# A change to a kernel

A Trainium2 kernel in Tile. Each change is traced through the code before it is run; then its result is given, and at the end why.

## The inputs

The reference program's inputs, by name, type and shape:

~~~text
x: float32 [128, 128, 256]
adj: int32 [128, 128, 128]
L0_gnn_weight: float32 [3, 256, 256]
L0_gnn_w_ih: float32 [768, 256]
L0_gnn_w_hh: float32 [768, 256]
L0_gnn_b_ih: float32 [768]
L0_gnn_b_hh: float32 [768]
L1_gnn_W: float32 [256, 256]
L1_gnn_a: float32 [1, 512]
~~~

## The kernel

This version passes the check below. Lines that stand in the diff are not repeated here, as marked.

~~~python
from contextlib import ExitStack
import concourse.bass as bass
import concourse.tile as tile
from concourse import mybir
from concourse.masks import make_identity
from concourse._compat import with_exitstack
F32 = mybir.dt.float32
I32 = mybir.dt.int32
AF = mybir.ActivationFunctionType
ALU = mybir.AluOpType
AX = mybir.AxisListType
P = 128
D = 256
C = D // P
G = 4
T = G * P
H = T // 2
NL = 3
EPS = 1e-5
ALPHA = 0.2
BIG = 1e30
@with_exitstack
def preln_gnn_kernel(
    ctx: ExitStack,
    tc: tile.TileContext,
    x: bass.AP,
    adj: bass.AP,
    weight_t: bass.AP,
    w_ih_t: bass.AP,
    w_hh_t: bass.AP,
    b_ih: bass.AP,
    b_hh: bass.AP,
    gat_w: bass.AP,
    gat_w_t: bass.AP,
    gat_a: bass.AP,
    out: bass.AP,
):
    nc = tc.nc
    B = x.shape[0]
    NG = B // G
    const = ctx.enter_context(tc.tile_pool(name="const", bufs=1))
# ... lines 42 to 47 stand in the diff
    def load(g):
        xt = io.tile([P, G, D], F32, tag="xt", name=f"xt_{g}")
        nc.sync.dma_start(xt, x[g * G : (g + 1) * G].rearrange("b t d -> t b d"))
        at = io.tile([P, G, P], I32, tag="at", name=f"at_{g}", bufs=2)
        nc.sync.dma_start(at, adj[g * G : (g + 1) * G].rearrange("b s t -> s b t"))
        return xt, at
    loaded = {0: load(0)}
    setup = ExitStack()
    once = setup.enter_context(tc.tile_pool(name="once", bufs=1))
    ident = const.tile([P, P], F32, name="ident")
    make_identity(nc, ident)
    mhalf = const.tile([P, G], F32, name="mhalf")
    nc.gpsimd.memset(mhalf, -0.5)
    wih = once.tile([P, C, 3 * D], F32, name="wih")
    nc.sync.dma_start(wih, w_ih_t.rearrange("(c p) o -> p c o", p=P))
    wt = once.tile([P, NL, C, D], F32, name="wt")
    nc.sync.dma_start(
        wt.rearrange("p l c d -> p (l c) d"),
        weight_t.rearrange("l (c p) d -> p (l c) d", p=P),
    )
    whh = once.tile([P, C, 3 * D], F32, name="whh")
    nc.sync.dma_start(whh, w_hh_t.rearrange("(c p) o -> p c o", p=P))
    bih = const.tile([P, 3 * C], F32, name="bih")
    nc.sync.dma_start(bih, b_ih)
    bhh = const.tile([P, 3 * C], F32, name="bhh")
    nc.sync.dma_start(bhh, b_hh)
    gw = once.tile([P, C, D], F32, name="gw")
    nc.sync.dma_start(gw, gat_w.rearrange("(c p) f -> p c f", p=P))
    gwt = const.tile([P, C, D], F32, name="gwt")
    nc.sync.dma_start(gwt, gat_w_t.rearrange("(c p) o -> p c o", p=P))
    ga = const.tile([P, 2 * C], F32, name="ga")
    nc.sync.dma_start(ga, gat_a)
    brz = const.tile([P, 2 * C], F32, name="brz")
    nc.vector.tensor_add(brz, bih[:, 0 : 2 * C], bhh[:, 0 : 2 * C])
    nc.vector.tensor_scalar_mul(brz, brz, 0.5)
    bhn = const.tile([P, C], F32, name="bhn")
    nc.vector.tensor_scalar_mul(bhn, bhh[:, 2 * C : 3 * C], 0.5)
    wf = once.tile([P, NL, C, 3 * D], F32, name="wf")
    for l in range(NL):
        for c in range(C):
            for n in range(2):
# ... lines 89 to 100 stand in the diff
    def stationary_sums(w, name):
        s = const.tile([P, 3, 7, P], F32, name=f"s_{name}")
        v = w.rearrange("p k (g o m) -> p k g o m", g=3, o=2)
        eng = nc.gpsimd
        w11, w21 = v[:, 0, :, 0, :], v[:, 0, :, 1, :]
        w12, w22 = v[:, 1, :, 0, :], v[:, 1, :, 1, :]
        eng.tensor_tensor(s[:, :, S1, :], w21, w22, ALU.add)
        eng.tensor_tensor(s[:, :, S2, :], s[:, :, S1, :], w11, ALU.subtract)
        eng.tensor_tensor(s[:, :, S3, :], w11, w21, ALU.subtract)
        eng.tensor_tensor(s[:, :, S4, :], w12, s[:, :, S2, :], ALU.subtract)
        eng.tensor_scalar(s[:, :, N22, :], w22, -1.0, None, ALU.mult)
        nc.scalar.copy(s[:, :, W11, :], w11)
        nc.scalar.copy(s[:, :, W12, :], w12)
        return s
    s_hh = stationary_sums(whh, "hh")
    s_f = [stationary_sums(wf[:, l], f"f{l}") for l in range(NL)]
    zero = once.tile([P, T], F32, name="zero")
    nc.vector.memset(zero, 0.0)
    c1 = ps_sum.tile([P, 2, T], F32, name="c1")
    c2 = ps_sum.tile([P, 2, H], F32, name="c2")
# ... lines 121 to 127 stand in the diff
    for i in range(2):
        pa = gate_bank(f"pa_{i}")
# ... lines 130 to 453 stand in the diff
    import concourse.bacc as bacc
    from concourse.bass_utils import run_bass_kernel_spmd
    def laid(a):
        return np.ascontiguousarray(a)
    arrays = {
        "in_x": laid(x),
        "in_adj": laid(adj),
        "in_weight_t": laid(np.asarray(L0_gnn_weight).transpose(0, 2, 1)),
        "in_w_ih_t": laid(np.asarray(L0_gnn_w_ih).T),
        "in_w_hh_t": laid(np.asarray(L0_gnn_w_hh).T),
        "in_b_ih": laid(np.asarray(L0_gnn_b_ih).reshape(-1, P).T),
        "in_b_hh": laid(np.asarray(L0_gnn_b_hh).reshape(-1, P).T),
        "in_gat_w": laid(L1_gnn_W),
        "in_gat_w_t": laid(np.asarray(L1_gnn_W).T),
        "in_gat_a": laid(np.asarray(L1_gnn_a).reshape(-1, P).T),
    }
    nc = bacc.Bacc("TRN2", target_bir_lowering=False, num_devices=1)
    args = [
        nc.dram_tensor(name, a.shape, mybir.dt.from_np(a.dtype), kind="ExternalInput").ap()
        for name, a in arrays.items()
    ]
    args.append(nc.dram_tensor("out_0", _OUT, F32, kind="ExternalOutput").ap())
    with tile.TileContext(nc) as tc:
        preln_gnn_kernel(tc, *args)
    r = run_bass_kernel_spmd(nc, [arrays], core_ids=[0])
    return r.results[0]["out_0"]
~~~

## The check

Each version is built for the chip and then run in the instruction-level simulator with its race detector on. The run must end, and the outputs must be finite and agree with the reference within bounds. A version can fail by a data race, a semaphore race, a deadlock, NaN or inf, wrong values, a read of memory that it has not written, or a refusal by the build. The simulator fills memory that was never written with NaN and refuses most reads of bytes that still belong to an earlier tile. Tile gives a tile its slot at its first write; tiles of one tag take their slots in the order in which the code first writes them, while other ready work may be reordered; a deadlock over slots is found when the kernel is built. The race detector takes semaphore waits and drains, with what follows from them, as order. Queue order serves between TensorE's matmuls and transposes, except in the row-tile case below; on another engine it does not order a compute instruction's write after an earlier compute instruction's read, whatever the distance. It also counts as data races, when nothing orders them, two engines on one PSUM bank and 32-partition quadrant, reads included; two matmuls from different row tiles of one tiling mode into one bank and quadrant; and two Pool instructions in which different Q7 cores both read or both write the same 16 partitions, the cores being counted from each operand's start partition. A wait on an engine's compute instruction covers its earlier compute instructions. Most reads of SBUF or PSUM bytes last written under another tensor's name are refused, padding included.

## Change 1, to the kernel above

~~~diff
--- before.py
+++ after.py
@@ -42,6 +42,9 @@
     io = ctx.enter_context(tc.tile_pool(name="io", bufs=6))
     ps_sum = ctx.enter_context(tc.tile_pool(name="ps_sum", bufs=1, space=bass.MemoryType.PSUM))
     ps_misc = ctx.enter_context(tc.tile_pool(name="ps_misc", bufs=3, space=bass.MemoryType.PSUM))
+    def on_pe(instruction):
+        tc.keep_in_program_order(instruction)
+    put = on_pe
     def misc_bank(name):
         return ps_misc.tile([P, T], F32, tag="misc", name=name)
     gate_bank = misc_bank
@@ -89,12 +92,14 @@
                 cols = slice(n * 3 * P, (n + 1) * 3 * P)
                 pw = gate_bank(f"pw_{l}_{c}_{n}")
                 for k in range(C):
-                    nc.tensor.matmul(
-                        pw[:, 0 : 3 * P],
-                        wt[:, l, k, c * P : (c + 1) * P],
-                        wih[:, k, cols],
-                        start=(k == 0),
-                        stop=(k == C - 1),
+                    on_pe(
+                        nc.tensor.matmul(
+                            pw[:, 0 : 3 * P],
+                            wt[:, l, k, c * P : (c + 1) * P],
+                            wih[:, k, cols],
+                            start=(k == 0),
+                            stop=(k == C - 1),
+                        )
                     )
                 nc.vector.tensor_copy(wf[:, l, c, cols], pw[:, 0 : 3 * P])
     S1, S2, S3, S4, N22, W11, W12 = range(7)
@@ -121,7 +126,7 @@
     u = ps_sum.tile([P, 2, H], F32, name="u")
     m7 = ps_sum.tile([P, 2, H], F32, name="m7")
     for bank in (c1[:, 0, :], c1[:, 1, :], c2.rearrange("p g t -> p (g t)")):
-        nc.tensor.matmul(bank, ident, zero, start=True, stop=True)
+        on_pe(nc.tensor.matmul(bank, ident, zero, start=True, stop=True))
     ab = once.tile([P, 2, C, P], F32, name="ab")
     nc.gpsimd.memset(ab, 1.0)
     wa = const.tile([P, 2, D], F32, name="wa")
@@ -130,324 +135,479 @@
         for k in range(C):
             col = i * C + k
             nc.vector.tensor_scalar_mul(ab[:, i, k, :], ab[:, i, k, :], ga[:, col : col + 1])
-            nc.tensor.matmul(
-                pa[:, 0:D], ab[:, i, k, :], gw[:, k, :], start=(k == 0), stop=(k == C - 1)
+            on_pe(
+                nc.tensor.matmul(
+                    pa[:, 0:D], ab[:, i, k, :], gw[:, k, :], start=(k == 0), stop=(k == C - 1)
+                )
             )
         nc.vector.tensor_copy(wa[:, i, :], pa[:, 0:D])
     setup.close()
     work = ctx.enter_context(tc.tile_pool(name="work", bufs=2))
     gate = ctx.enter_context(tc.tile_pool(name="gate", bufs=2))
     small = ctx.enter_context(tc.tile_pool(name="small", bufs=4))
-    def norm_scales(src, name):
+    PE, ACT, DVE, DVE2, POOL = "PE", "ACT", "DVE", "DVE2", "POOL"
+    HOP = 0.15
+    class Order:
+        def __init__(self):
+            self.free = dict.fromkeys((PE, ACT, DVE, POOL, "port"), 0.0)
+            self.tasks = []
+        def begin(self, engine, ready):
+            start = max(self.free[DVE if engine == DVE2 else engine], ready + HOP)
+            if engine in (DVE2, POOL):
+                start = max(start, self.free["port"])
+            return start
+        def take(self, engine, length, ready):
+            done = self.begin(engine, ready) + length
+            self.free[DVE if engine == DVE2 else engine] = done
+            if engine in (DVE2, POOL):
+                self.free["port"] = done
+            return done
+        def add(self, rank, generator):
+            task = [rank, generator, next(generator, None)]
+            if task[2] is not None:
+                self.tasks.append(task)
+                self.tasks.sort(key=lambda t: t[0])
+            return task
+        def issue(self, task):
+            done = self.take(*task[2])
+            try:
+                task[2] = task[1].send(done)
+            except StopIteration:
+                task[2] = None
+                self.tasks.remove(task)
+            return done
+        def fill(self, until, close=()):
+            while True:
+                best = None
+                for task in self.tasks:
+                    engine, length, ready = task[2]
+                    if engine == PE:
+                        continue
+                    start = self.begin(engine, ready)
+                    late = start + length > until + 0.1 if engine[:3] in close else start >= until
+                    if not late and (best is None or start < best[0] - 0.05):
+                        best = start, task
+                if best is None:
+                    return
+                self.issue(best[1])
+        def matmuls(self, most):
+            end = self.free[PE] + most
+            while True:
+                for task in self.tasks:
+                    engine, length, ready = task[2]
+                    if engine == PE and ready + HOP <= self.free[PE] + 0.05 and self.free[PE] < end:
+                        self.issue(task)
+                        break
+                else:
+                    return
+        def finish(self, tasks):
+            tasks = [t for t in tasks if t[2] is not None]
+            while tasks:
+                best = None
+                for task in self.tasks:
+                    start = self.begin(task[2][0], task[2][2])
+                    if best is None or start < best[0] - 0.05:
+                        best = start, task
+                self.issue(best[1])
+                tasks = [t for t in tasks if t[2] is not None]
+    order = Order()
+    def norm_scales(src, ready, name):
         st = small.tile([P, G, 6], F32, tag="st", name=f"st_{name}")
         mv = small.tile([P, G, 2], F32, tag="mv", name=f"mv_{name}")
         for k in range(G):
-            nc.vector.bn_stats(st[:, k, :], src[:, k, :])
-            nc.vector.bn_aggr(mv[:, k, :], st[:, k, :])
+            t = yield DVE, 0.31, ready
+            put(nc.vector.bn_stats(st[:, k, :], src[:, k, :]))
+            t = yield DVE, 0.1, t - HOP
+            put(nc.vector.bn_aggr(mv[:, k, :], st[:, k, :]))
+        t = yield DVE, 0.08, t - HOP
         ve = small.tile([P, G], F32, tag="ve", name=f"ve_{name}")
-        nc.vector.tensor_scalar_add(ve, mv[:, :, 1], EPS)
+        put(nc.vector.tensor_scalar_add(ve, mv[:, :, 1], EPS))
+        t = yield POOL, 1.05, t
         rstd = small.tile([P, G], F32, tag="rstd", name=f"rstd_{name}")
-        nc.gpsimd.tensor_tensor(rstd, ve, mhalf, ALU.pow)
+        put(nc.gpsimd.tensor_tensor(rstd, ve, mhalf, ALU.pow))
+        t = yield POOL, 0.2, t - HOP
         nm = small.tile([P, G], F32, tag="nmean", name=f"nmean_{name}")
-        nc.gpsimd.tensor_scalar(nm, mv[:, :, 0], -1.0, None, ALU.mult)
+        put(nc.gpsimd.tensor_scalar(nm, mv[:, :, 0], -1.0, None, ALU.mult))
+        t = yield POOL, 0.2, t - HOP
         nb = small.tile([P, G], F32, tag="nb", name=f"nb_{name}")
-        nc.gpsimd.tensor_tensor(nb, nm, rstd, ALU.mult)
-        return rstd, nb
-    def norm_apply(src, rstd, nb, name):
-        h = work.tile([P, G, D], F32, tag="h", name=f"h_{name}", bufs=5)
+        put(nc.gpsimd.tensor_tensor(nb, nm, rstd, ALU.mult))
+        return rstd, nb, t
+    def norm_apply(src, rstd, nb, ready, name):
+        h = None
         for k in range(G):
-            nc.scalar.activation(
+            t = yield ACT, 0.5, ready
+            if h is None:
+                h = work.tile([P, G, D], F32, tag="h", name=f"h_{name}", bufs=5)
+            put(nc.scalar.activation(
                 h[:, k, :], src[:, k, :], AF.Relu, bias=nb[:, k : k + 1], scale=rstd[:, k : k + 1]
-            )
-        return h
+            ))
+        return h, t
     def columns_tile(tag, name):
         return work.tile(
             [P, C, T], F32, tag=tag, name=f"{tag}_{name}", bufs=6 if tag == "hT" else 2
         )
     T1, D1, T2, T4, T3 = range(5)
-    def moving_sums(X, name, eng):
+    def moving_sums(X, ready, name, eng, engine, scale):
+        yield engine, 0.36 * scale, ready
         t = work.tile([P, 5, H], F32, tag=f"t{name[0]}", name=f"t_{name}")
-        eng.tensor_tensor(t[:, T3, :], X[:, 1, H:T], X[:, 0, H:T], ALU.subtract)
-        eng.tensor_tensor(t[:, T1 : D1 + 1, :], X[:, :, H:T], X[:, :, 0:H], ALU.subtract)
-        eng.tensor_tensor(t[:, T2, :], X[:, 1, H:T], t[:, T1, :], ALU.subtract)
-        eng.tensor_tensor(t[:, T4, :], t[:, D1, :], t[:, T1, :], ALU.subtract)
-        return t
-    def to_columns(h, name):
-        hT = columns_tile("hT", name)
+        put(eng.tensor_tensor(t[:, T3, :], X[:, 1, H:T], X[:, 0, H:T], ALU.subtract))
+        yield engine, 0.62 * scale, ready
+        put(eng.tensor_tensor(t[:, T1 : D1 + 1, :], X[:, :, H:T], X[:, :, 0:H], ALU.subtract))
+        yield engine, 0.36 * scale, ready
+        put(eng.tensor_tensor(t[:, T2, :], X[:, 1, H:T], t[:, T1, :], ALU.subtract))
+        done = yield engine, 0.36 * scale, ready
+        put(eng.tensor_tensor(t[:, T4, :], t[:, D1, :], t[:, T1, :], ALU.subtract))
+        return t, done
+    def to_columns(h, ready, name):
+        hT = None
         for c in range(C):
+            t = yield PE, 0.44, ready
+            if hT is None:
+                hT = columns_tile("hT", name)
             pt = misc_bank(f"pt_{name}_{c}")
             for k in range(G):
-                nc.tensor.transpose(
+                put(nc.tensor.transpose(
                     pt[:, k * P : (k + 1) * P], h[:, k, c * P : (c + 1) * P], ident
-                )
-            if c == 0:
-                nc.scalar.copy(hT[:, c, :], pt)
-            else:
-                nc.vector.tensor_copy(hT[:, c, :], pt)
-        return hT
-    def to_rows(hT, name):
+                ))
+            t = yield ACT, 0.57, t
+            put(nc.scalar.copy(hT[:, c, :], pt))
+        return hT, t
+    def to_rows(hT, ready, name):
         for half in range(G // 2):
+            t = yield PE, 0.44, ready
             pt = misc_bank(f"pr_{name}_{half}").rearrange("p (k d) -> p k d", d=D)
             for k in range(2):
                 for c in range(C):
-                    t = half * 2 + k
-                    nc.tensor.transpose(
-                        pt[:, k, c * P : (c + 1) * P], hT[:, c, t * P : (t + 1) * P], ident
-                    )
-            yield half, pt
-    def aggregate(h, hT, A, name):
-        aT = columns_tile("aT", name)
+                    n = half * 2 + k
+                    put(nc.tensor.transpose(
+                        pt[:, k, c * P : (c + 1) * P], hT[:, c, n * P : (n + 1) * P], ident
+                    ))
+            yield half, pt, t
+    def rows(s, ready, name):
+        parts = to_rows(s.hT, ready, name)
+        op = next(parts)
+        h = None
+        while True:
+            done = yield op
+            half, pt, t = parts.send(done)
+            t = yield ACT, 0.57, t
+            if h is None:
+                h = work.tile([P, G, D], F32, tag="h", name=f"h_{name}", bufs=5)
+            put(nc.scalar.copy(h[:, half * 2 : half * 2 + 2, :], pt))
+            op = next(parts, None)
+            if op is None:
+                return h, t
+    def hidden_sums(s, ready, name):
+        s.tH, s.tH_ready = yield from moving_sums(s.hT, ready, f"h_{name}", nc.gpsimd, POOL, 2.0)
+    def inputs(s, ready):
+        name = f"{s.g}_{s.l}"
+        s.hidden = order.add(1, hidden_sums(s, ready, name))
+        if s.l:
+            s.h, ready = yield from rows(s, ready, name)
+        aT = None
         for c in range(C):
+            t = yield PE, 0.9, ready
+            if aT is None:
+                aT = columns_tile("aT", name)
             pa = misc_bank(f"pa_{name}_{c}")
             for k in range(G):
-                nc.tensor.matmul(
+                put(nc.tensor.matmul(
                     pa[:, k * P : (k + 1) * P],
-                    h[:, k, c * P : (c + 1) * P],
-                    A[:, k, :],
+                    s.h[:, k, c * P : (c + 1) * P],
+                    s.A[:, k, :],
                     start=True,
                     stop=True,
-                )
-            if c == 0:
-                nc.scalar.copy(aT[:, c, :], pa)
-            else:
-                nc.vector.tensor_copy(aT[:, c, :], pa)
-        tH = moving_sums(hT, f"h_{name}", nc.gpsimd)
-        tA = moving_sums(aT, f"a_{name}", nc.vector)
-        return aT, tH, tA
-    def gru_step(l, hT, aT, tH, tA, name):
+                ))
+            t = yield ACT, 0.57, t
+            put(nc.scalar.copy(aT[:, c, :], pa))
+        s.aT = aT
+        s.tA, s.operands_ready = yield from moving_sums(aT, t, f"a_{name}", nc.vector, DVE2, 1.0)
+    def candidate(s, r, hn, v, ready):
+        for o in (1, 0):
+            s.v_ready[o] = yield DVE2, 0.62, ready[o]
+            put(nc.vector.scalar_tensor_tensor(
+                v[:, o, :], r[:, o, :], 1.0, hn[:, o, :], ALU.add, ALU.mult
+            ))
+    def state(s, v, z, d, ready):
+        old, new = s.hT, columns_tile("hT", f"{s.g}_{s.l}")
+        t = [0.0, 0.0]
+        for o in (1, 0):
+            n = v[:, o, :]
+            t[o] = yield ACT, 0.66, ready[o]
+            put(nc.scalar.activation(
+                n, n, AF.Tanh, bias=bih[:, 2 * C + o : 2 * C + o + 1], scale=1.0
+            ))
+            t[o] = yield POOL, 1.25, t[o]
+            put(nc.gpsimd.tensor_tensor(d[:, o, :], old[:, o, :], n, ALU.subtract))
+        for o in (1, 0):
+            n = v[:, o, :]
+            t[o] = yield DVE2, 0.62, t[o]
+            put(nc.vector.scalar_tensor_tensor(
+                d[:, o, :], z[:, o, :], 1.0, d[:, o, :], ALU.add, ALU.mult
+            ))
+            t[o] = yield DVE2, 0.62, t[o] - HOP
+            put(nc.vector.scalar_tensor_tensor(new[:, o, :], d[:, o, :], 0.5, n, ALU.mult, ALU.add))
+        s.hT = new
+        s.l += 1
+        if s.l < NL:
+            s.task = order.add(1, inputs(s, t[0]))
+        else:
+            order.add(2, epilogue(s, t[0]))
+    def gru_step(s, last):
+        name = f"{s.g}_{s.l}"
+        l, hT, aT, tH, tA = s.l, s.hT, s.aT, s.tH, s.tA
         def half(X, c, n):
             return X[:, c, n * H : (n + 1) * H]
         hid, given = (s_hh, hT, tH), (s_f[l], aT, tA)
-        def blocks(gates, pre, m):
-            def pair(to, weight, raw, sums, first=False):
-                for q, (gate_no, ends) in enumerate(gates):
-                    for i, (S, X, t) in enumerate(ends):
-                        nc.tensor.matmul(
-                            to(q), S[:, gate_no, weight, :], half(X, *raw) if raw else t[:, sums, :],
-                            start=first and q == 0 and i == 0, stop=(i == len(ends) - 1),
-                            skip_group_check=True,
-                        )
-            pair(lambda q: u[:, q, :], W11, (0, 0), None, first=True)
-            nc.scalar.copy(c1[:, :, 0:H], u)
-            pair(lambda q: m7[:, q, :], S3, None, T3, first=True)
-            pair(lambda q: u[:, q, :], S2, None, T2)
-            nc.scalar.copy(c2, u)
-            nc.vector.tensor_copy(m, m7)
-            yield
-            pair(lambda q: c1[:, q, 0:H], W12, (1, 0), None)
-            pair(lambda q: u[:, q, :], S1, None, T1)
-            nc.scalar.copy(c1[:, :, H:T], u)
-            nc.vector.tensor_tensor(pre[:, :, 1, :], u, m, ALU.add)
-            pair(lambda q: c2[:, q, :], N22, None, T4)
-            nc.vector.tensor_tensor(pre[:, :, 0, :], c2, m, ALU.add)
-            pair(lambda q: c1[:, q, H:T], S4, (1, 1), None)
-        def sums(pre, q, o):
-            return pre[:, q, :, :].rearrange("p n t -> p (n t)") if o else c1[:, q, :]
-        pre = gate.tile([P, 2, 2, H], F32, tag="pre", name=f"pre_{name}", bufs=1)
-        m = gate.tile([P, 2, H], F32, tag="m", name=f"m_{name}", bufs=1)
-        yield from blocks([(0, (hid, given)), (1, (hid, given))], pre, m)
+        def product(gates, to, weight, raw, sums, ready=0.0, first=False, close=()):
+            for q, (gate_no, ends) in enumerate(gates):
+                for i, (S, X, t) in enumerate(ends):
+                    put(nc.tensor.matmul(
+                        to(q), S[:, gate_no, weight, :], half(X, *raw) if raw else t[:, sums, :],
+                        start=first and q == 0 and i == 0, stop=(i == len(ends) - 1),
+                        skip_group_check=True,
+                    ))
+            done = order.take(PE, 1.3, ready)
+            order.fill(done, close)
+            order.matmuls(1.0)
+            return done
+        def blocks(no, gates):
+            m = gate.tile([P, 2, H], F32, tag="m", name=f"m_{name}_{no}")
+            c22 = gate.tile([P, 2, H], F32, tag="c22", name=f"c22_{name}_{no}")
+            done = product(gates, lambda q: u[:, q, :], W11, (0, 0), None, banks["u"], True, (ACT,))
+            t = order.take(ACT, 0.57, max(done, banks["c1"]))
+            put(nc.scalar.copy(c1[:, :, 0:H], u))
+            done = product(gates, lambda q: m7[:, q, :], S3, None, T3, 0.0, True, (ACT,))
+            tm = order.take(ACT, 0.57, done)
+            put(nc.scalar.copy(m, m7))
+            done = product(gates, lambda q: u[:, q, :], S2, None, T2, t, False, (DVE,))
+            t = order.take(DVE, 0.62, max(done, tm, banks["c2"]))
+            put(nc.vector.tensor_tensor(c2, u, m, ALU.add))
+            product(gates, lambda q: c1[:, q, 0:H], W12, (1, 0), None)
+            done = product(gates, lambda q: u[:, q, :], S1, None, T1, t, False, (ACT,))
+            t = order.take(ACT, 0.57, done)
+            put(nc.scalar.copy(c1[:, :, H:T], u))
+            order.fill(t, (DVE,))
+            tc22 = banks["u"] = order.take(DVE, 0.62, t)
+            put(nc.vector.tensor_tensor(c22, u, m, ALU.add))
+            done = product(gates, lambda q: c2[:, q, :], N22, None, T4, 0.0, False, (ACT, DVE))
+            yield c22, tc22, done
+            done = product(
+                gates, lambda q: c1[:, q, H:T], S4, (1, 1), None, t, False, (ACT, DVE)
+            )
+            yield c22, tc22, done
+        phase = blocks(0, [(0, (hid, given)), (2, (hid,))])
+        c22, t22, done = next(phase)
         r = gate.tile([P, C, T], F32, tag="r", name=f"r_{name}", bufs=1)
+        hn = gate.tile([P, C, T], F32, tag="hn", name=f"hn_{name}", bufs=1)
+        v = gate.tile([P, C, T], F32, tag="v", name=f"v_{name}")
+        def reset(o, cols, src, length, ready):
+            t = order.take(ACT, length, ready)
+            put(nc.scalar.activation(
+                r[:, o, cols], src, AF.Tanh, bias=brz[:, o : o + 1], scale=0.5
+            ))
+            return t
+        def state_half(o, cols, src, length, ready):
+            t = order.take(DVE, length, ready)
+            put(nc.vector.tensor_scalar(
+                hn[:, o, cols], src, bhh[:, 2 * C + o : 2 * C + o + 1], 0.5, ALU.add, ALU.mult
+            ))
+            return t
+        low, high, full = slice(0, H), slice(H, T), slice(0, T)
+        reset(1, low, c2[:, 0, :], 0.38, done)
+        tb = reset(1, high, c22[:, 0, :], 0.38, t22)
+        banks["c2"] = state_half(1, low, c2[:, 1, :], 0.38, done)
+        ta = state_half(1, high, c22[:, 1, :], 0.38, t22)
+        _, _, done = next(phase)
+        t = reset(0, full, c1[:, 0, :], 0.64, done)
+        banks["c1"] = max(t, state_half(0, full, c1[:, 1, :], 0.64, done))
+        s.v_ready = [0.0, 0.0]
+        half_task = order.add(0, candidate(s, r, hn, v, (banks["c1"], max(ta, tb))))
+        phase = blocks(1, [(1, (hid, given)), (2, (given,))])
+        c22, t22, done = next(phase)
+        order.finish([half_task])
+        order.finish([last])
         z = gate.tile([P, C, T], F32, tag="z", name=f"z_{name}", bufs=1)
-        for o in (0, 1):
-            for q, to in ((0, r), (1, z)):
-                nc.scalar.activation(
-                    to[:, o, :], sums(pre, q, o),
-                    AF.Tanh, bias=brz[:, q * C + o : q * C + o + 1], scale=0.5,
-                )
-        yield
-        pre = gate.tile([P, 2, 2, H], F32, tag="pre2", name=f"pre2_{name}", bufs=1)
-        m = gate.tile([P, 2, H], F32, tag="m2", name=f"m2_{name}", bufs=1)
-        yield from blocks([(2, (hid,)), (2, (given,))], pre, m)
-        hn = gate.tile([P, C, T], F32, tag="hn", name=f"hn_{name}", bufs=1)
-        new = columns_tile("hT", name)
-        for o in range(C):
-            nc.scalar.activation(
-                hn[:, o, :], sums(pre, 0, o), AF.Identity, bias=bhn[:, o : o + 1], scale=0.5
-            )
-            v = gate.tile([P, T], F32, tag="v", name=f"v_{name}_{o}")
-            nc.vector.scalar_tensor_tensor(v, r[:, o, :], 1.0, hn[:, o, :], ALU.add, ALU.mult)
-            nc.vector.tensor_add(v, v, sums(pre, 1, o))
-            n = v
-            nc.scalar.activation(
-                n, v, AF.Tanh, bias=bih[:, 2 * C + o : 2 * C + o + 1], scale=1.0
-            )
-            d = gate.tile([P, T], F32, tag="d", name=f"d_{name}_{o}")
-            nc.gpsimd.tensor_tensor(d, hT[:, o, :], n, ALU.subtract)
-            nc.vector.scalar_tensor_tensor(d, z[:, o, :], 1.0, d, ALU.add, ALU.mult)
-            nc.vector.scalar_tensor_tensor(new[:, o, :], d, 0.5, n, ALU.mult, ALU.add)
-        yield
-        return new
+        d = gate.tile([P, C, T], F32, tag="d", name=f"d_{name}", bufs=1)
+        def update(o, cols, src, length, ready):
+            t = order.take(ACT, length, ready)
+            put(nc.scalar.activation(
+                z[:, o, cols], src, AF.Tanh, bias=brz[:, C + o : C + o + 1], scale=0.5
+            ))
+            return t
+        def add_half(o, cols, src, length, ready):
+            t = order.take(DVE, length, max(ready, s.v_ready[o]))
+            put(nc.vector.tensor_tensor(v[:, o, cols], v[:, o, cols], src, ALU.add))
+            return t
+        tz = update(1, low, c2[:, 0, :], 0.38, done)
+        banks["c2"] = max(tz, add_half(1, low, c2[:, 1, :], 0.38, done))
+        update(1, high, c22[:, 0, :], 0.38, t22)
+        tv = add_half(1, high, c22[:, 1, :], 0.38, t22)
+        _, _, done = next(phase)
+        t0 = add_half(0, full, c1[:, 1, :], 0.62, done)
+        t = update(0, full, c1[:, 0, :], 0.64, done)
+        banks["c1"] = max(t, t0)
+        return order.add(0, state(s, v, z, d, (t0, tv)))
+    banks = dict.fromkeys(("u", "c1", "c2"), 0.0)
     class Group:
         def __init__(self, g):
-            self.g = g
+            self.g, self.l = g, 0
             self.xt, self.at = loaded.pop(g) if g in loaded else load(g)
-    def prologue(s):
+    def prologue(s, ready):
         g = s.g
+        t = yield DVE, 0.36, ready
         s.A = work.tile([P, G, P], F32, tag="A", name=f"A_{g}", bufs=4)
-        nc.vector.tensor_scalar(s.A, s.at, 0.0, None, ALU.not_equal)
-        rstd, nb = norm_scales(s.xt, f"a{g}")
-        yield
-        s.h = norm_apply(s.xt, rstd, nb, f"a{g}")
-        yield
-        s.hT = to_columns(s.h, f"a{g}")
-        s.ready = True
-    def inputs(s, l):
-        g = s.g
-        if l:
-            s.h = work.tile([P, G, D], F32, tag="h", name=f"h_{g}_{l}", bufs=5)
-            for half, pt in to_rows(s.hT, f"{g}_{l}"):
-                rows = slice(half * 2, half * 2 + 2)
-                if half == 0:
-                    nc.scalar.copy(s.h[:, rows, :], pt)
-                else:
-                    nc.vector.tensor_copy(s.h[:, rows, :], pt)
-        yield
-        s.operands = aggregate(s.h, s.hT, s.A, f"{g}_{l}")
-    def step(s, l):
-        s.hT = yield from gru_step(l, s.hT, *s.operands, f"{s.g}_{l}")
-    def epilogue(s):
+        put(nc.vector.tensor_scalar(s.A, s.at, 0.0, None, ALU.not_equal))
+        rstd, nb, t = yield from norm_scales(s.xt, ready, f"a{g}")
+        s.h, t = yield from norm_apply(s.xt, rstd, nb, t, f"a{g}")
+        s.hT, s.hT_ready = yield from to_columns(s.h, t, f"a{g}")
+    def epilogue(s, ready):
         g = s.g
         x1 = s.xt
-        for half, pt in to_rows(s.hT, f"{g}_o"):
-            rows = slice(half * 2, half * 2 + 2)
-            nc.vector.tensor_add(x1[:, rows, :], x1[:, rows, :], pt)
-        off = work.tile([P, G, P], F32, tag="off", name=f"off_{g}", bufs=1)
-        nc.gpsimd.tensor_scalar(off, s.A, -1.0, BIG, ALU.add, ALU.mult)
-        rstd, nb = norm_scales(x1, f"b{g}")
-        yield
-        h = norm_apply(x1, rstd, nb, f"b{g}")
-        yield
+        parts = to_rows(s.hT, ready, f"{g}_o")
+        op = next(parts)
+        while op is not None:
+            done = yield op
+            half, pt, t = parts.send(done)
+            t = yield DVE, 0.62, t
+            n = slice(half * 2, half * 2 + 2)
+            put(nc.vector.tensor_add(x1[:, n, :], x1[:, n, :], pt))
+            op = next(parts, None)
+        rstd, nb, t = yield from norm_scales(x1, t - HOP, f"b{g}")
+        h, t = yield from norm_apply(x1, rstd, nb, t, f"b{g}")
         v = small.tile([P, 2, G], F32, tag="s", name=f"s_{g}")
         for i in (1, 0):
             for k in range(G):
+                t = yield DVE2, 0.47, t
                 junk = work.tile([P, D], F32, tag="junk", name=f"junk_{g}_{k}_{i}", bufs=1)
-                nc.vector.scalar_tensor_tensor(
+                put(nc.vector.scalar_tensor_tensor(
                     junk, h[:, k, :], 1.0, wa[:, i, :], ALU.mult, ALU.mult,
                     accum_out=v[:, i, k : k + 1],
-                )
-        yield
+                ))
+        t = yield PE, 0.44, t
         p2 = misc_bank(f"ps2_{g}")
         for k in range(G):
-            nc.tensor.transpose(
+            put(nc.tensor.transpose(
                 p2[:, k * P : (k + 1) * P], v[:, 1, k : k + 1].to_broadcast([P, P]), ident
-            )
-        e = work.tile([P, G, P], F32, tag="e", name=f"e_{g}")
+            ))
+        ready = t
+        e = None
         for k in range(G):
-            nc.scalar.activation(
+            t = yield ACT, 0.3, ready
+            if e is None:
+                e = work.tile([P, G, P], F32, tag="e", name=f"e_{g}")
+            put(nc.scalar.activation(
                 e[:, k, :], p2[:, k * P : (k + 1) * P], AF.Identity,
                 bias=v[:, 0, k : k + 1], scale=1.0,
-            )
-        yield
+            ))
         le = e
-        nc.vector.scalar_tensor_tensor(le, e, ALPHA, e, ALU.mult, ALU.max)
-        nc.gpsimd.tensor_tensor(le, le, off, ALU.add)
-        yield
+        t = yield DVE2, 0.62, t
+        put(nc.vector.scalar_tensor_tensor(le, e, ALPHA, e, ALU.mult, ALU.max))
+        off_ready = yield POOL, 0.6, ready
+        off = work.tile([P, G, P], F32, tag="off", name=f"off_{g}", bufs=1)
+        put(nc.gpsimd.tensor_scalar(off, s.A, -1.0, BIG, ALU.add, ALU.mult))
+        t = yield POOL, 1.25, max(t, off_ready)
+        put(nc.gpsimd.tensor_tensor(le, le, off, ALU.add))
+        t = yield DVE, 0.62, t
         nm = small.tile([P, G], F32, tag="nm", name=f"nm_{g}")
-        nc.vector.tensor_reduce(nm, le, AX.X, ALU.max, negate=True)
+        put(nc.vector.tensor_reduce(nm, le, AX.X, ALU.max, negate=True))
         pr = le
+        ready = t
         total = small.tile([P, G], F32, tag="total", name=f"total_{g}")
         for k in range(G):
-            nc.scalar.activation(
+            t = yield ACT, 0.5, ready
+            put(nc.scalar.activation(
                 pr[:, k, :], le[:, k, :], AF.Exp, bias=nm[:, k : k + 1], scale=1.0,
                 accum_out=total[:, k : k + 1],
-            )
-        yield
-        inv = small.tile([P, G], F32, tag="inv", name=f"inv_{g}")
-        nc.vector.reciprocal(inv, total)
-        rs = small.tile([P, G], F32, tag="rs", name=f"rs_{g}")
-        nc.vector.scalar_tensor_tensor(rs, nm, BIG / 10, inv, ALU.is_lt, ALU.mult)
+            ))
+        ready = t
+        t = yield PE, 0.44, ready
         pp = misc_bank(f"pp_{g}")
         for k in range(G):
-            nc.tensor.transpose(pp[:, k * P : (k + 1) * P], pr[:, k, :], ident)
+            put(nc.tensor.transpose(pp[:, k * P : (k + 1) * P], pr[:, k, :], ident))
+        t = yield ACT, 0.57, t
         prT = work.tile([P, G, P], F32, tag="prT", name=f"prT_{g}")
-        nc.scalar.copy(prT.rearrange("p k s -> p (k s)"), pp)
-        yield
-        hs = work.tile([P, C, T], F32, tag="hs", name=f"hs_{g}")
+        put(nc.scalar.copy(prT.rearrange("p k s -> p (k s)"), pp))
+        yield DVE, 0.1, ready
+        inv = small.tile([P, G], F32, tag="inv", name=f"inv_{g}")
+        put(nc.vector.reciprocal(inv, total))
+        yield DVE, 0.1, ready
+        rs = small.tile([P, G], F32, tag="rs", name=f"rs_{g}")
+        put(nc.vector.scalar_tensor_tensor(rs, nm, BIG / 10, inv, ALU.is_lt, ALU.mult))
+        ready = t
+        hs = None
         for c in range(C):
+            t = yield PE, 0.9, ready
+            if hs is None:
+                hs = work.tile([P, C, T], F32, tag="hs", name=f"hs_{g}")
             pq = misc_bank(f"pq_{g}_{c}")
             for k in range(G):
-                nc.tensor.matmul(
+                put(nc.tensor.matmul(
                     pq[:, k * P : (k + 1) * P],
                     h[:, k, c * P : (c + 1) * P],
                     prT[:, k, :],
                     start=True,
                     stop=True,
-                )
-            if c == 0:
-                nc.scalar.copy(hs[:, c, :], pq)
-            else:
-                nc.vector.tensor_copy(hs[:, c, :], pq)
-        yield
+                ))
+            t = yield ACT, 0.57, t
+            put(nc.scalar.copy(hs[:, c, :], pq))
+        ready = t
         for half in range(G // 2):
+            t = yield PE, 1.73, ready
             po = misc_bank(f"po_{g}_{half}").rearrange("p (k d) -> p k d", d=D)
             for j in range(2):
                 k = half * 2 + j
                 for c in range(C):
-                    nc.tensor.matmul(
+                    put(nc.tensor.matmul(
                         po[:, j, :], hs[:, c, k * P : (k + 1) * P], gwt[:, c, :],
                         start=(c == 0), stop=(c == C - 1),
-                    )
+                    ))
             for j in range(2):
                 k = half * 2 + j
-                nc.vector.scalar_tensor_tensor(
+                t2 = yield DVE, 0.4, t
+                put(nc.vector.scalar_tensor_tensor(
                     x1[:, k, :], po[:, j, :], rs[:, k : k + 1], x1[:, k, :], ALU.mult, ALU.add
-                )
+                ))
         nc.sync.dma_start(out[g * G : (g + 1) * G].rearrange("b t d -> t b d"), x1)
     pending = list(range(NG))
     waiting = []
-    before, after = [], []
-    def light():
-        for queue in (after, before):
-            if queue and next(queue[0], "end") == "end":
-                queue.pop(0)
     def admit():
         if pending:
             s = Group(pending.pop(0))
+            s.prologue = order.add(3, prologue(s, order.free[PE] + 8.0 if s.g > 1 else 0.0))
             waiting.append(s)
-            before.append(prologue(s))
     def enter():
         if not waiting:
             return None
         s = waiting.pop(0)
-        while not getattr(s, "ready", False):
-            if next(before[0], "end") == "end":
-                before.pop(0)
-        s.l = 0
+        order.finish([s.prologue])
+        s.task = order.add(1, inputs(s, s.hT_ready))
+        s.state = s.task
         admit()
         return s
     admit()
     admit()
     lanes = [enter(), None]
-    made = [inputs(lanes[0], 0), None]
+    last = lanes[0].task
     turn = 0
     while lanes[0] or lanes[1]:
         me, other = turn % 2, (turn + 1) % 2
         turn += 1
         if lanes[other] is None:
             lanes[other] = enter()
-            made[other] = inputs(lanes[other], 0) if lanes[other] else None
         s = lanes[me]
         if s is None:
             continue
-        for _ in made[me]:
-            pass
-        quarters = step(s, s.l)
-        for q in range(4):
-            next(quarters)
-            if q in (1, 2) and made[other]:
-                next(made[other], None)
-            light()
-        next(quarters, None)
-        s.l += 1
-        if s.l < NL:
-            made[me] = inputs(s, s.l)
-        else:
-            after.append(epilogue(s))
-            lanes[me] = made[me] = None
-    while after:
-        for queue in list(after):
-            if next(queue, "end") == "end":
-                after.remove(queue)
+        order.finish([s.state])
+        order.finish([s.task, s.hidden])
+        at = max(s.operands_ready, s.tH_ready) - 1.3
+        order.free[PE] = max(order.free[PE], at)
+        final = s.l == NL - 1
+        last = s.state = gru_step(s, last)
+        if final:
+            lanes[me] = None
+    while order.tasks:
+        order.finish(list(order.tasks))
 _OUT = (128, 128, 256)
 def kernel(x, adj, L0_gnn_weight, L0_gnn_w_ih, L0_gnn_w_hh, L0_gnn_b_ih, L0_gnn_b_hh, L1_gnn_W, L1_gnn_a):
     import numpy as np
~~~

### Trace

1. The hunks, in order.
 - Hunk 1 adds `on_pe` and `put`, both calling `tc.keep_in_program_order`.
 - Hunk 2 wraps the `wf` matmuls (misc banks, `wf`).
 - Hunk 3 wraps the three `ident`/`zero` matmuls (c1, c2 banks).
 - Hunk 4 adds the `Order` list scheduler and turns the norms, transposes, sums, prologue, inputs, state and epilogue into generators. `gru_step` is rewritten: tags `m`, `c22`, `r`, `hn`, `v`, `z`, `d` replace `pre`, `pre2`, `m2`. `off` moves later in the epilogue. The driver loop now works on `order`. Pool sizes kept: xt 6, at 2, h 5, hT 6, A 4.

2. PSUM count. c1 is [P,2,512] F32, two banks; c2, u and m7 take one each; misc takes three. That is 8 of 8, unchanged.

3. Is the accumulation in `blocks` still right? `u` gets W11 with `start=first and q == 0 and i == 0`, which clears its bank; the q=1 first matmul finds clear bits and overwrites. S2 then S1 add to it. c2 becomes u+m by VectorE, then N22 adds. The Trainium skill says VectorE writes leave the bits alone, so the bits of c2 must be set: the `ident`/`zero` matmuls with `start=True` wrote all three banks and no later start touches c1 or c2. The old result was (u after S2)+N22·T4+m for the low half and (u after S1)+m for the high half; the new c2 and c22 hold the same two sums. Values agree.

4. Operands. `tensor_tensor(c2, u, m, ALU.add)` has u in PSUM and m in SBUF: one PSUM input, legal. `add_half` reads v in SBUF and c2, c1 or c22: again at most one PSUM input. GpSimd takes `old`, `n`, `le`, `off`, all SBUF. `state_half` computes (src+bhh)*0.5, equal to the former 0.5*src+bhn. Legal.

5. Gate space. With T*4 = 2 KiB: before, pre 4, m 2, r 4, z 4, pre2 4, m2 2, hn 4, v 4, d 4 = 32 KiB. After, m 4, c22 4, r 4, hn 4, v 8, z 4, d 4 = 32 KiB. No growth.

6. Generator protocol. `to_rows` yields an operation, receives `done`, and returns `half, pt, t` from that `send`; the callers then take `next(parts, None)`. `inputs` sets `s.hidden` during its first `next`, before anyone reads it. `state` sets `s.task` before it ends, and `order.finish([last])` ran before that group steps again. No unset name is met.

7. The slots under kept order need trips by hand. `at` (2 slots): `enter` finishes the prologue of g before admitting g+2, so the read of at_g precedes the load of at_{g+2}; closed by `order.finish([s.prologue])`. hT (6): `new` is first written after both subtracts that read `old` are issued; two lanes, two waiting groups and up to two epilogues make 6, with each new tile replacing its own old one. That fits.

8. Tag A, 4 slots: `s.A = work.tile([P, G, P], F32, tag="A", name=f"A_{g}", bufs=4)`. Its last reader is now `put(nc.gpsimd.tensor_scalar(off, s.A, -1.0, BIG, ...))`. Previously `off` came before the epilogue's first yield; now it follows the four `e` activations and `le`. Can A_4 be written in program order before off_0?
 - Turn 0: g0 and g1 are in lanes; g2 and g3 are admitted. During turns 0 to 4, A_0 to A_3 are written: four slots full.
 - Turn 4: lane 0 runs g0 with l=2, `final`, so `lanes[0] = None`; its `state` task is pending.
 - Turn 5: `lanes[other]` is None, so `enter()` takes g2 and `admit()` adds prologue(g4), ready at `order.free[PE] + 8.0`. Call that PE time T. off_0 has not been issued: the epilogue of g0 does not even exist until `state` ends.

9. Times in turn 5 by the model's own lengths. State of g0: tanh, subtract and four DVE2 operations, about T+5 or T+6. Epilogue: two `to_rows` halves and adds, about 2; four bn_stats/bn_aggr pairs and `ve`, about 1.8; POOL 1.05+0.2+0.2, about 1.6; four norm activations, about 2.2; eight DVE2 operations of 0.47 plus HOP, about 5; PE 0.44; four `e` of 0.3; `le`. Then off_0, near T+20 even without contention. A_4 is a DVE task of 0.36 ready at T+8.15.

10. Could rank 3 hold A_4 back that long? `fill` picks the earliest start, and rank only decides within 0.05. A_4's start is max(free DVE, T+8.15), so every other DVE task is at best a tie; it loses only to tasks already ready. DVE waits for POOL and ACT inside the norm chain, and DVE2 also waits on "port", so gaps exist well before T+20. The 14 products of a turn span 18.2, so the fills cover this stretch. A_4 therefore comes before off_0. The same holds for bn_stats of g4, and rstd_a4 on POOL falls near T+12, also ahead of off_0.

11. Does that close a cycle? A_4 needs a slot; A_0, A_1, A_2 and A_3 all still have their `off` reads ahead. A_4 on VectorE waits for off_0 on GpSimd. Every compute instruction is passed to `put`, so off_0 stays behind rstd_a4 on its queue; rstd_a4 reads `ve_a4`, written on VectorE after A_4. Engine queues of these two are strict FIFO by the Trainium skill. So A_4 waits for off_0, off_0 for rstd_a4, rstd_a4 for ve_a4, ve_a4 for A_4. If the kept order is global, the cycle is shorter still. The body of `keep_in_program_order` is not printed; its name promises at least order per engine.

12. Remaining tags, briefly. h (5): epilogue tiles of g0 and g1, waiting g4 and g5 and one `rows` tile can reach five; tight, met later than step 8. xt (6): the load of g6 comes at turn 11, long after the output of g0. `junk` and `off` with one slot are used by one epilogue at a time or nearly so.

13. Weighing. Arithmetic, banks and operands hold. The slot cycle on tag A appears at the first admission after a lane ends, on the fixed schedule the code computes, and is met when the kernel is built. The step that leaves doubt is the hand estimate of T+8 against T+20, a wide margin. The forecast is a deadlock over the slots of A.

Verdict before the run: it deadlocks (chance of passing: 22 in 100).

### Result

The version deadlocked.

~~~text
DeadlockException: Deadlock detected!
Tile xt_6_1982 (needed by I-1983, InstDMACopy from kernel.py::53) is waiting for a slot of tag 'xt' of pool 'io' (bufs=6); all of that tag's slots are held by xt_0_67, xt_1_217, xt_2_282, xt_3_319, xt_4_983, xt_5_1133.
Tile at_6_1984 (needed by I-1985, InstDMACopy from kernel.py::55) is waiting for a slot of tag 'at' of pool 'io' (bufs=2); all of that tag's slots are held by at_4_985, at_5_1135.
Tile A_4_1055 (needed by I-1056, InstTensorScalarPtr from kernel.py::460) is waiting for a slot of tag 'A' of pool 'work' (bufs=4); all of that tag's slots are held by A_0_221, A_1_235, A_2_352, A_3_389.
If the tiles on a line above must be live at the same time, raise bufs= for their tag or give some of them another tag.
  line 636, in kernel: with tile.TileContext(nc) as tc:
~~~

## Trying a fix

Steps 8 to 11 found it: A_4_1055 waits at line 460 while A_0_221 to A_3_389 hold the four slots; the at and xt waits follow. A_4 must come after off_0. Writing A at lane entry, before `admit()`, supplies that without scarce SBUF.

~~~diff
--- before.py
+++ after.py
@@ -456,7 +456,4 @@
     def prologue(s, ready):
         g = s.g
-        t = yield DVE, 0.36, ready
-        s.A = work.tile([P, G, P], F32, tag="A", name=f"A_{g}", bufs=4)
-        put(nc.vector.tensor_scalar(s.A, s.at, 0.0, None, ALU.not_equal))
         rstd, nb, t = yield from norm_scales(s.xt, ready, f"a{g}")
         s.h, t = yield from norm_apply(s.xt, rstd, nb, t, f"a{g}")
@@ -582,4 +579,7 @@
         s = waiting.pop(0)
         order.finish([s.prologue])
+        s.hT_ready = max(s.hT_ready, order.take(DVE, 0.36, 0.0))
+        s.A = work.tile([P, G, P], F32, tag="A", name=f"A_{s.g}", bufs=4)
+        put(nc.vector.tensor_scalar(s.A, s.at, 0.0, None, ALU.not_equal))
         s.task = order.add(1, inputs(s, s.hT_ready))
         s.state = s.task
~~~

A_4 now comes at turn 11, six turns after the last step of g0, so off_0 is issued well before it. The read of at_g still precedes the load of at_{g+2}, and no byte is added where about 212,288 of about 212,800 are counted. What may still show is a hidden wait: three misc banks serve interleaved generators, and h reaches five tiles. Both look just sufficient. Chance of passing: 77 in 100.

The patched version passed the check.

The pass confirms that writing `A` at lane entry ends the wait, and that the feared waits over `h` and the misc banks do not stop this build; the patched version was not run on a chip. It cures the fault. In the forecast, "six turns after the last step of g0" is false: turn 4 to turn 11 is seven. Given up is filling `A` into idle VectorE time; moving `off` forward is another, untested place.

## Why change 1 failed

The code's own emission order supplies the rule: a tag with four slots deadlocks when its fifth first write comes before the last read of every tile that holds one and those reads wait for that write or for work queued behind it, and `put` fixes that order on each engine. In the older kernel `off` stood before the epilogue's first yield, and these instructions were not kept in order.

On a chip. The build stops while the instructions are being ordered, so no program exists and nothing reaches a chip.

The trace in hindsight. The forecast was right. Steps 8 to 11 decided it. Recounted, the 32 KiB of gate space, the 8 banks and 14 × 1.3 = 18.2 hold.

Step 11 is false in "Every compute instruction is passed to `put`": the copies into `wf` and `wa` and all of `stationary_sums` are unwrapped. The instructions of its cycle are wrapped, so the finding stands.

Step 8 is slightly off in "During turns 0 to 4, A_0 to A_3 are written": the first `enter()`, before the loop, finishes g0's prologue, so `A_0` is written before turn 0. The four slots are full by turn 5 all the same. In step 1 only `c22` is a new tag; `m`, `r`, `hn`, `v`, `z` and `d` stood before. Step 1 is also false in that `prologue`, `inputs` and `epilogue` are turned into generators: the older kernel's versions already contain `yield`.

The result settles that `A_4` came too early. The link through `rstd_a4` rests on time estimates and on the unprinted body of `keep_in_program_order`; the message does not name it. On `h` in step 12 the failing run has no line; the patched version was built, so five slots serve its schedule.

To carry over. When a change pins issue order, or under a pinned order moves a tile's last read later or a first write of its tag earlier, count by hand, at each first write of that tag, the tiles that still have a read to come, the new one included. The count must not exceed `bufs` where those reads wait for the new tile's first write or for work queued behind it. Where it would, put the new tile's first write after the last read of an old one, move that read forward, or raise `bufs` if space allows.
